# A change to a kernel

A Trainium2 kernel in raw Bass. Each change is traced through the code before it is run; then its result is given, and at the end why.

## The inputs

From the reference program:

~~~python
kernel_name = 'mk_vit_tower_cls_d4_tok_img768_r4_22caa5'
~~~

The reference program's inputs, by name, type and shape:

~~~text
x: float32 [64, 3, 84, 84]
cls_tok: float32 [1, 1, 192]
L0_tok_conv_w: float32 [192, 3, 16, 16]
L0_tok_conv_b: float32 [192]
L0_tok_pos_table: float32 [1024, 192]
L0_attn_qA: float32 [192, 48]
L0_attn_qB: float32 [48, 192]
L0_attn_kA: float32 [192, 48]
L0_attn_kB: float32 [48, 192]
L0_attn_vA: float32 [192, 48]
L0_attn_vB: float32 [48, 192]
L0_attn_o_w: float32 [192, 192]
L0_ffn_gate_w: float32 [192, 32]
L0_ffn_gate_b: float32 [32]
L0_ffn_w1: float32 [32, 192, 768]
L0_ffn_b1: float32 [32, 768]
L0_ffn_w2: float32 [32, 768, 192]
L0_ffn_b2: float32 [32, 192]
L1_attn_qkv_w: float32 [2304, 192]
L1_attn_proj_w: float32 [192, 768]
L1_attn_proj_b: float32 [192]
L1_attn_tab_kv: float32 [30, 64]
L1_attn_tab_kh: float32 [30, 64]
L1_attn_tab_vv: float32 [30, 64]
L1_attn_tab_vh: float32 [30, 64]
L1_ffn_Wg: float32 [192, 8]
L1_ffn_W1: float32 [8, 192, 768]
L1_ffn_b1: float32 [8, 768]
L1_ffn_W2: float32 [8, 768, 192]
L1_ffn_b2: float32 [8, 192]
L2_attn_qkv_w: float32 [576, 192]
L2_attn_proj_w: float32 [192, 192]
L2_attn_proj_b: float32 [192]
L2_attn_rand_matrix: float32 [12, 16, 32]
L2_ffn_ln1_g: float32 [192]
L2_ffn_ln1_b: float32 [192]
L2_ffn_in_w: float32 [576, 192]
L2_ffn_in_b: float32 [576]
L2_ffn_out_w: float32 [192, 192]
L2_ffn_out_b: float32 [192]
L2_ffn_mlp_w1: float32 [192, 768]
L2_ffn_mlp_b1: float32 [768]
L2_ffn_mlp_w2: float32 [768, 192]
L2_ffn_mlp_b2: float32 [192]
L2_ffn_ln2_g: float32 [192]
L2_ffn_ln2_b: float32 [192]
L2_ffn_gate_w: float32 [4, 192]
L2_ffn_gate_b: float32 [4]
L2_ffn_exp_w1: float32 [4, 192, 768]
L2_ffn_exp_b1: float32 [4, 768]
L2_ffn_exp_w2: float32 [4, 768, 192]
L2_ffn_exp_b2: float32 [4, 192]
L3_attn_Wq: float32 [192, 192]
L3_attn_bq: float32 [192]
L3_attn_Wk: float32 [192, 192]
L3_attn_bk: float32 [192]
L3_attn_Wv: float32 [192, 192]
L3_attn_bv: float32 [192]
L3_attn_Wo: float32 [192, 192]
L3_attn_bo: float32 [192]
L3_ffn_g1: float32 [192]
L3_ffn_b1: float32 [192]
L3_ffn_g2: float32 [192]
L3_ffn_b2: float32 [192]
L3_ffn_Wr: float32 [192]
L3_ffn_br: float32 []
L3_ffn_Wq: float32 [192, 192]
L3_ffn_bq: float32 [192]
L3_ffn_Wk: float32 [192, 192]
L3_ffn_bk: float32 [192]
L3_ffn_Wv: float32 [192, 192]
L3_ffn_bv: float32 [192]
L3_ffn_Wo: float32 [192, 192]
L3_ffn_bo: float32 [192]
L3_ffn_Wm: float32 [192, 192]
L3_ffn_bm: float32 [192]
L3_ffn_W1: float32 [192, 768]
L3_ffn_bf1: float32 [768]
L3_ffn_W2: float32 [768, 192]
L3_ffn_bf2: float32 [192]
~~~

## The kernel

This version passes the check below. Parts that the changes do not touch are left out, as marked.

~~~python
import numpy as np
import concourse.bass as bass
from concourse import mybir
from contextlib import ExitStack
F32 = mybir.dt.float32
F32R = mybir.dt.float32r
I32 = mybir.dt.int32
ALU = mybir.AluOpType
ACT = mybir.ActivationFunctionType
AX = mybir.AxisListType
D = 192
DA = 128
# ... lines 13 to 16 left out
TILES = TOK // 128
HID = 768
HC = HID // 128
PIX = 768
BLOCKS = [(0, 3), (3, 3), (6, 3), (9, 4)]
RAW = 2 * HID + HC * D
# ... lines 23 to 28 left out
        self.sem, self.at = sem, at
# ... lines 30 to 39 left out
        self.at, self.n = {}, 0
        for name, width in spec:
            self.at[name] = (self.n, width)
            self.n += width
    def __getitem__(self, name):
        a, w = self.at[name]
        return slice(a, a + w)
    def lo(self, name):
        return self.at[name][0]
SHAPE_COLS = Columns([("ident", 128), ("head16", 6), ("head32", 3), ("head64", 2), ("cos", SLOT), ("sin", SLOT),
                      ("causal", SLOT), ("halfnorm", D), ("rowcol", 10), ("outside", 1), ("order8", 8)])
DATA_COLS = Columns([("L0_b1", 32 * HC), ("L1_b1", 8 * HC), ("L2m_b1", HC), ("L2e_b1", 4 * HC), ("L3_b1", HC),
                     ("L2f_qb", 2), ("L2f_kb", 2), ("L3a_qb", 2), ("L3a_kb", 2), ("L3f_qb", 2), ("L3f_kb", 2),
                     ("L2f_vb", 2), ("L3a_vb", 2), ("L3f_vb", 2),
                     ("L1_ob", 2), ("L2a_ob", 2), ("L2f_ob", 2), ("L3a_ob", 2), ("L3f_ob", 2),
                     ("ln_L2f1", 4), ("ln_L2f2", 4), ("ln_L3f1", 4), ("ln_L3f2", 4),
                     ("L0_g", 64), ("L1_g", 16), ("L2_g", 8), ("L3_r", 4),
                     ("L0_b2", D), ("L1_b2", D), ("L2e_b2", D),
                     ("rand", 2 * D), ("tabk", 40), ("tabv", 64)])
ROW_COLS = Columns([("ones", 128), ("L0_gb", 32), ("L1_gb", 8), ("L2_gb", 4),
                    ("L3_br", 2), ("L2m_b2", D), ("L3_b2", D),
                    ("L3_bo", D), ("L3_bm", D)])
def vit_tower(nc, a, out, stop=99):
    ctx = ExitStack()
    def sb(name, shape, dt=F32, scope=None):
        return (scope or ctx).enter_context(nc.sbuf_tensor(name, shape, dt))
    def pb(name):
        return ctx.enter_context(nc.psum_tensor(name, [128, 512], F32))
    signals = {}
    def signal(name, start=START):
        signals[name] = Signal(ctx.enter_context(nc.semaphore(name)), start)
        return signals[name]
    with ctx:
        h_tok = sb("h_tok", [128, TILES, D])
        y_tok = sb("y_tok", [128, TILES, D])
        n_tok = sb("n_tok", [128, TILES, D])
        feat = sb("feat", [128, 2, TOK])
        XP = TOK + 8
        xa_hi = sb("xa_hi", [128, XP], F32R)
        xa_lo = sb("xa_lo", [128, XP], F32R)
        xb = sb("xb", [128, XP], F32R)
        shp = sb("shp", [128, SHAPE_COLS.n])
        dat = sb("dat", [128, DATA_COLS.n])
        row = sb("row", [1, ROW_COLS.n])
        gate = sb("gate", [128, TILES, 32])
        gate_t = feat[0:32, 1, :]
        gsc = feat[:, 0, :].rearrange("p (k n) -> p k n", k=4)
        stats = sb("stats", [128, TILES, 6])
        mv = sb("mv", [128, TILES, 2])
        rstd = sb("rstd", [128, 4, TILES])
# ... lines 90 to 102 stand in the diff
        pix = sb("pix", [128, PIX // 128, TOK], scope=cv)
        conv_w = sb("conv_w", [128, PIX // 128, D], scope=cv)
# ... lines 105 to 111 stand in the diff
        sb("wp_narrow_low", [128, NARROW], F32R, nr)
        spare_low = sb("spare_low", [128, AW - NARROW], scope=nr)
        nr.close()
        at = ExitStack()
        wp_hi = sb("wp_hi", [128, AW], F32R, at)
        wp_lo = sb("wp_lo", [128, AW], F32R, at)
        xs = sb("xs", [128, 3, 2, 128], F32R, at)
        o_hi = sb("o_hi", [128, 6 * 208], F32R, at)
        o_lo = sb("o_lo", [128, 6 * 208], F32R, at)
        rw = ExitStack()
        wp_raw = sb("wp_raw", [128, AW], scope=rw)
        low = sb("low", [48, 3 * 256 + 5 * D], scope=rw)
        rw.close()
        q_t = sb("q_t", [128, 4 * 424], scope=at)
        k_t = sb("k_t", [128, 4, 416], scope=at)
        k_x = sb("k_x", [128, 12 * 416], scope=at)
        v_x = sb("v_x", [128, 2 * 1536 + 128], scope=at)
        z_t = [sb(f"z_t{j}", [128, 12, SLOT], scope=at) for j in range(2)]
        p_t = [sb(f"p_t{j}", [128, 12, 32], scope=at) for j in range(2)]
        p_x = [sb(f"p_x{j}", [128, 12, 32], scope=at) for j in range(2)]
        o_f = sb("o_f", [128, 2 * 6 * 208], scope=at)
        m12 = sb("m12", [128, 4, 12], scope=at)
        rel = [sb(f"rel{j}", [128, 12, 20], scope=at) for j in range(2)]
        bits = sb("bits", [128, 12, SLOT], scope=at)
        rel_u = sb("rel_u", [128, 2, 12, 5], scope=at)
        rel_a = sb("rel_a", [128, 12, 32], scope=at)
        at.close()
        bank = [pb(f"bank{j}") for j in range(8)]
        pix_in = [ctx.enter_context(nc.semaphore(f"pix_in{c}")) for c in range(PIX // 128)]
        names = ["consts_in", "conv_in", "phase_done", "dve_step", "act_step", "pool_step",
                 "w_in0", "w_in1", "w_split", "h_full", "h_act", "h_split", "y_full", "y_used", "att_in",
                 "job_full", "job_used", "staged", "bd_zero", "bd_full", "qk_ready", "s_full", "s_used", "z_full", "p_full",
                 "px_full", "av_full", "av_used", "t_full", "t_used", "out_done", "bridge", "k_done",
                 "o_split", "it_dve", "holds", "root", "normed", "hi_full", "scale_full", "lo_full", "hi_step", "rel_table", "att_hi", "att_ready"]
        s = {n: signal(n) for n in names}
        s["consts_in"].at = s["w_in0"].at = s["w_in1"].at = s["att_in"].at = s["out_done"].at = s["bridge"].at = 0
        s["phase_done"].at = s["conv_in"].at = 0
        phases = []
        def base(**adds):
            b = {k: signals[k].at for k in adds}
            for k, v in adds.items():
                signals[k].at += v
            return b
        def hold(eng):
            eng.sem_inc(s["holds"].sem, 1)
        def chain(eng, sig, n):
            def link(ins):
# ... lines 159 to 162 left out
        def beside(phase, *others):
            def in_turn(parts):
                def run_parts(eng):
                    for part in parts:
                        part(eng)
                return run_parts
            all_of = (phase,) + others
            return {kind: in_turn([ph[kind] for ph in all_of if kind in ph]) for kind in
                    ("sync", "tensor", "scalar", "vector", "gpsimd") if any(kind in ph for ph in all_of)}
# ... lines 172 to 176 left out
        def conv_phase():
# ... lines 178 to 195 left out
                    pe.wait_ge(s["job_used"].sem, b["job_used"] + t - 7)
# ... lines 197 to 199 left out
            def vector(dve):
                dve.wait_ge(s["consts_in"].sem, 16 * CONSTS)
                for t in range(TILES):
                    dve.wait_ge(s["job_full"].sem, b["job_full"] + t + 1)
                    nc.vector.tensor_tensor(h_tok[:, t, :], bank[t % 8][:, 0:D], tok0[:, t, :],
                                            ALU.add).then_inc(s["job_used"].sem, 1)
            phases.append(dict(tensor=tensor, vector=vector))
        def norm_phase(src, dst, *others):
# ... lines 208 to 234 left out
            phases.append(beside(dict(vector=vector, scalar=scalar), *others))
# ... lines 236 to 240 left out
        def features_phase(src, *others, ln=None, norm_of=None):
            b = base(t_full=4, t_used=4, dve_step=2 * TILES + 4, root=4, normed=4, hi_full=4, scale_full=4, lo_full=4, hi_step=8 if ln else 0)
# ... lines 243 to 245 left out
            def tensor(pe):
                for i, (t0, n) in enumerate(TBLK):
                    if norm_of is not None:
# ... lines 249 to 255 left out
            def scalar(act):
# ... lines 257 to 261 left out
                def normalise(i):
                    t0, n = TBLK[i]
                    act.wait_ge(s["scale_full"].sem, b["scale_full"] + i + 1)
                    for t in range(t0, t0 + n):
                        ins = nc.scalar.activation(src[:, t, :], norm_of[:, t, :], ACT.Identity,
                                                   bias=rstd[:, 3, t:t + 1], scale=rstd[:, 2, t:t + 1])
                    ins.then_inc(s["normed"].sem, 1)
                def high(i):
                    t0, n = TBLK[i]
                    act.wait_ge(s["t_full"].sem, b["t_full"] + i + 1)
                    for part in range(2):
                        src_p = banks(i, n)[part]
                        c = slice(128 * t0, 128 * (t0 + n))
                        for o in ((feat[:, part, c],) if ln else ((xa_hi, xb)[part][:, c],)):
                            if ln:
                                g = DATA_COLS.lo(ln) + part
# ... lines 278 to 282 left out
                if norm_of is not None:
# ... lines 284 to 286 left out
                    normalise(0)
                    root(2)
                    normalise(1)
                    root(3)
                    high(0)
                    normalise(2)
                    normalise(3)
# ... lines 294 to 297 left out
            def vector(dve):
                def statistics(i):
                    t0, n = TBLK[i]
                    first = b["dve_step"] + 2 * t0 + i
                    for t in range(t0, t0 + n):
                        nc.vector.bn_stats(stats[:, t, :], norm_of[:, t, :]).then_inc(s["dve_step"].sem, 1)
# ... lines 304 to 318 left out
                if norm_of is not None:
# ... lines 320 to 327 left out
                for i, (t0, n) in enumerate(TBLK):
# ... lines 329 to 331 left out
                    va, vb = (feat[:, 0, c], feat[64:128, 1, c]) if ln else (pa, pbk[64:128, :])
                    if ln:
# ... lines 334 to 339 left out
            if norm_of is None:
                for name in ("dve_step", "root", "normed", "scale_full", "t_used"):
                    signals[name].at = b[name]
            phases.append(beside(dict(tensor=tensor, scalar=scalar, vector=vector), *others))
# ... lines 344 to 349 left out
        def gates(E, g_col, gb_col, kind):
# ... lines 351 to 364 left out
                pe.wait_ge(s["job_used"].sem, b["job_used"] + 4)
# ... lines 366 to 387 left out
                        .then_inc(s["job_used"].sem, 1)
# ... lines 389 to 404 left out
                dve.wait_ge(s["job_full"].sem, b["job_full"] + 5)
                lg = bank[0][:, 0:TILES * E].rearrange("p (t e) -> p t e", e=E)
                link(nc.vector.tensor_copy(v3(3), lg))
                mx = sml[:, 0:TILES]
                def first_of(eq_src, target, dst):
                    order = shp[:, SHAPE_COLS["order8"]][:, 0:E].unsqueeze(1).to_broadcast(n3)
                    link(nc.vector.tensor_tensor(dst, eq_src, bc(target.unsqueeze(2), n3), ALU.is_equal))
                    link(nc.vector.tensor_tensor(dst, dst, order, ALU.mult))
                    link(nc.vector.tensor_reduce(sml[:, 48:48 + TILES], dst, AX.X, ALU.max))
                    link(nc.vector.tensor_tensor(dst, dst, bc(sml[:, 48:48 + TILES].unsqueeze(2), n3),
                                                 ALU.is_equal))
                link(nc.vector.tensor_reduce(mx, v3(3), AX.X, ALU.max))
                if kind != "top2":
                    link(nc.vector.tensor_tensor(v3(0), v3(3), bc(mx.unsqueeze(2), n3), ALU.subtract))
                    dve.wait_ge(s["act_step"].sem, b["act_step"] + 1)
                    link(nc.vector.tensor_reduce(sml[:, 16:16 + TILES], v3(1), AX.X, ALU.add))
                    link(nc.vector.reciprocal(sml[:, 32:32 + TILES], sml[:, 16:16 + TILES]))
                    inv = bc(sml[:, 32:32 + TILES].unsqueeze(2), n3)
                    if kind == "softmax":
                        link(nc.vector.tensor_tensor(G, v3(1), inv, ALU.mult))
                    else:
                        first_of(v3(3), mx, v3(2))
                        link(nc.vector.tensor_tensor(G, v3(2), inv, ALU.mult))
                else:
                    m2 = sml[:, 64:64 + TILES]
                    first_of(v3(3), mx, v3(2))
                    link(nc.vector.tensor_scalar(v3(1), v3(2), -BIG, None, ALU.mult))
                    link(nc.vector.tensor_tensor(v3(1), v3(1), v3(3), ALU.add))
                    link(nc.vector.tensor_reduce(m2, v3(1), AX.X, ALU.max))
                    link(nc.vector.tensor_copy(v3(3), v3(1)))
                    first = gsc[:, 0, 256:256 + TILES * E].rearrange("p (t e) -> p t e", e=E)
                    link(nc.vector.tensor_copy(first, v3(2)))
                    link(nc.vector.tensor_tensor(gsc[:, 0, 0:TILES], m2, mx, ALU.subtract))
                    dve.wait_ge(s["act_step"].sem, b["act_step"] + 1)
                    e2 = gsc[:, 1, 0:TILES]
                    link(nc.vector.tensor_scalar(sml[:, 16:16 + TILES], e2, 1.0, None, ALU.add))
                    link(nc.vector.reciprocal(sml[:, 32:32 + TILES], sml[:, 16:16 + TILES]))
                    link(nc.vector.tensor_tensor(sml[:, 80:80 + TILES], e2, sml[:, 32:32 + TILES], ALU.mult))
                    first_of(v3(3), m2, v3(2))
                    link(nc.vector.tensor_tensor(v3(2), v3(2), bc(sml[:, 80:80 + TILES].unsqueeze(2), n3),
                                                 ALU.mult))
                    link(nc.vector.tensor_tensor(first, first, bc(sml[:, 32:32 + TILES].unsqueeze(2), n3),
                                                 ALU.mult))
                    link(nc.vector.tensor_tensor(G, first, v3(2), ALU.add))
                assert n[0] == b["dve_step"] + steps
                dve.sem_inc(s["job_full"].sem, 1)
            return dict(tensor=(logits, turn), scalar=(exponents, keep_turned), vector=vector)
# ... lines 452 to 458 stand in the diff
                split_weights(pool, b, 0, 0, 0)
            return dict(sync=sync), dict(gpsimd=gpsimd), b
        def split_weights(pool, b, e, j, i, before_low=None):
            w_in, at = ((s["w_in0"], b["w_in0"]), (s["w_in1"], b["w_in1"]))[j]
            pool.wait_ge(w_in.sem, at + 16 * (i + 1))
            hold(pool)
            r1 = raw[j][:, 0:2 * HID].rearrange("p (k n) -> p k n", k=2)
            r2 = raw[j][:, 2 * HID:RAW].rearrange("p (c n) -> p c n", c=HC)
            nc.gpsimd.tensor_copy(w1_hi[j][:, :, :], r1).then_inc(s["w_split"].sem, 1)
            nc.gpsimd.tensor_copy(w2[j][:, :, 0:D], r2).then_inc(s["w_split"].sem, 1)
            if before_low:
                before_low()
            pool.wait_ge(s["w_split"].sem, b["w_split"] + 4 * e + 1)
            nc.gpsimd.tensor_tensor(w1_lo[j][:, :, :], r1, w1_hi[j][:, :, :].bitcast(F32),
                                    ALU.subtract).then_inc(s["w_split"].sem, 1)
            pool.wait_ge(s["w_split"].sem, b["w_split"] + 4 * e + 2)
            nc.gpsimd.tensor_tensor(w2[j][:, :, D:2 * D], r2, w2[j][:, :, 0:D].bitcast(F32),
                                    ALU.subtract).then_inc(s["w_split"].sem, 1)
        def experts_phase(E, dram, b1_col, b2_col, res, func, weights, gating=None):
            b = base(h_full=24 * E, h_act=24 * E, h_split=24 * E, y_full=TILES * (E + 1),
                     y_used=TILES * (E + 1), dve_step=(24 + TILES) * E)
            b.update(weights)
            w_in = [s["w_in0"], s["w_in1"]]
            STEPS = 24 + TILES
            def is_first(e):
                return isinstance(e, int) and e == 0
            def over_experts(eng, body, first=0):
                body(0, 0, 0)
                if E > 1:
                    body(1, 1, 0)
                    with eng.Fori(0, E // 2 - 1) as i:
                        body(2 * i + 2, 0, i + 1)
                        body(2 * i + 3, 1, i + 1)
            def sync(sp):
                if E > 2:
                    with sp.Fori(0, E // 2 - 1) as i:
                        for j in range(2):
                            sp.wait_ge(s["w_split"].sem, b["w_split"] + 4 * (2 * i + j + 1))
                            sp.dma_start(raw[j][:, :], dram[bass.ds(2 * i + j + 2, 1)]
                                         .rearrange("o p n -> p (o n)")).then_inc(w_in[j].sem, 16)
            def gpsimd(pool):
                def next_weights(e, j, i):
                    pool.wait_ge(s["h_split"].sem, b["h_split"] + 24 * e + 12)
                    def before_low():
                        pool.wait_ge(s["h_split"].sem, b["h_split"] + 24 * e + 24)
                        hold(pool)
                    split_weights(pool, b, e + 1, j, i, before_low)
# ... lines 506 to 510 left out
            def tensor(pe):
# ... lines 512 to 525 left out
                def up(e, j, k):
                    t0, nt = BLOCKS[k]
                    c = slice(128 * t0, 128 * (t0 + nt))
                    for m in range(HC):
# ... lines 530 to 536 left out
                def down(e, j, k):
                    t0, nt = BLOCKS[k]
                    for t in range(nt):
# ... lines 540 to 545 left out
                        for m in range(HC):
                            nc.tensor.matmul(o[:, 0:2 * D], hid_hi[k % 2][:, m, c], w2[j][:, m, :],
                                             start=m == 0, stop=False)
                            ins = nc.tensor.matmul(o[:, 0:D], hid_lo[k % 2][:, m, c], w2[j][:, m, 0:D],
                                                   start=False, stop=m == HC - 1)
# ... lines 551 to 561 left out
            def scalar(act):
# ... lines 563 to 565 left out
                def body(e, j, i):
                    for k, (t0, nt) in enumerate(BLOCKS):
                        for m in range(HC):
# ... lines 569 to 573 left out
                            bias = dat[:, col:col + 1] if E == 1 else dat[:, bass.ds(HC * e + col, 1)]
# ... lines 575 to 580 left out
            def vector(dve):
                if gating:
                    gating["vector"](dve)
                def add_second_biases():
                    for t in range(TILES):
                        dve.wait_ge(s["y_full"].sem, b["y_full"] + t + 1)
                        nc.vector.tensor_tensor(res[:, t, :], bank[t % 4][:, 0:D], res[:, t, :],
                                                ALU.add).then_inc(s["y_used"].sem, 1)
                def split(e, j, k):
# ... lines 590 to 595 left out
                    for m in range(HC):
# ... lines 597 to 599 left out
                        nc.vector.tensor_copy(hid_hi[k % 2][:, m, 0:w], h).then_inc(s["dve_step"].sem, 1)
                        dve.wait_ge(s["dve_step"].sem, b["dve_step"] + STEPS * e + 6 * k + m + 1
                                    + (BLOCKS[k - 1][0] if k > 1 else 0))
                        nc.vector.tensor_tensor(hid_lo[k % 2][:, m, 0:w], h,
                                                hid_hi[k % 2][:, m, 0:w].bitcast(F32),
                                                ALU.subtract).then_inc(s["h_split"].sem, 1)
                def gather(e, j, k):
                    t0, nt = BLOCKS[k]
                    for t in range(t0, t0 + nt):
# ... lines 609 to 612 left out
                        nc.vector.scalar_tensor_tensor(res[:, t, :], o[:, 0:D], g, res[:, t, :], ALU.mult,
# ... lines 614 to 616 left out
                        nc.vector.scalar_tensor_tensor(res[:, t, :], o[:, D:2 * D], g, res[:, t, :], ALU.mult,
                                                       ALU.add).then_inc(s["y_used"].sem, 1)
                def body(e, j, i):
                    split(e, j, 0)
                    if is_first(e):
                        add_second_biases()
                    for k in range(1, 4):
                        split(e, j, k)
# ... lines 625 to 627 left out
            phases.append(dict(tensor=tensor, scalar=scalar, vector=vector, gpsimd=gpsimd, sync=sync))
        def quantise_phase(x):
            b = base(dve_step=10, t_full=1, job_full=1)
            v = x[:, :, :].rearrange("p t d -> p (t d)")
            q = y_tok[:, :, :].rearrange("p t d -> p (t d)")
# ... lines 633 to 656 left out
            phases.append(dict(tensor=tensor, vector=vector))
        def route_phase():
# ... lines 659 to 670 left out
            def sync(sp):
                sp.wait_ge(s["phase_done"].sem, 3 * ROUTE[0])
                sp.dma_start(k_x[0:IMG, 1800:1800 + SLOT * SLOT], a["earlier"]).then_inc(s["bridge"].sem, 16)
                sp.wait_ge(s["job_used"].sem, b["job_used"] + 4)
                sp.dma_start(turn_d[0:1, :], s_row).then_inc(s["bridge"].sem, 16)
                sp.wait_ge(s["bridge"].sem, b["bridge"] + 32)
                sp.dma_start(s26, by_image(0)).then_inc(s["bridge"].sem, 16)
                sp.wait_ge(s["dve_step"].sem, b["dve_step"] + 9)
                sp.dma_start(by_image(1), w26).then_inc(s["bridge"].sem, 16)
                sp.dma_start(by_image(2), m26).then_inc(s["bridge"].sem, 16)
                sp.wait_ge(s["bridge"].sem, b["bridge"] + 80)
                sp.dma_start(w_row, turn_d[1:2, :]).then_inc(s["bridge"].sem, 16)
                sp.dma_start(m_row, turn_d[2:3, :]).then_inc(s["bridge"].sem, 16)
# ... lines 684 to 693 left out
                    pe.wait_ge(s["job_used"].sem, b["job_used"] + (4 if x < 4 else x + 1))
# ... lines 695 to 702 left out
                        .then_inc(s["job_used"].sem, 1)
# ... lines 704 to 737 left out
                            "p (c m t) -> p c m t", c=2, t=SLOT), AX.X, ALU.add).then_inc(s["job_used"].sem, 1)
                        dve.wait_ge(s["job_used"].sem, b["job_used"] + 4 + x + 1)
# ... lines 740 to 746 left out
                        t.then_inc(s["job_used"].sem, 1)
                        dve.wait_ge(s["job_used"].sem, b["job_used"] + 4 + x + 1)
# ... lines 749 to 754 left out
                            .then_inc(s["job_used"].sem, 1)
                        dve.wait_ge(s["job_used"].sem, b["job_used"] + 4 + x + 1)
# ... lines 757 to 762 left out
            phases.append(dict(tensor=tensor, scalar=scalar, vector=vector, sync=sync))
        mask_b = spare_low[:, 0:TOK]
        mask_row = wp_hi[0:1, MIXED_END:MIXED_END + TOK]
        bias_hi, bias_lo = (wp_hi[0:1, MIXED_END + TOK + D * j:MIXED_END + TOK + D * j + D] for j in range(2))
        ROUTE = [0]
        def add_phase(dst, src):
            def vector(dve):
                nc.vector.tensor_tensor(dst[:, :, :], dst[:, :, :], src[:, :, :], ALU.add)
            phases.append(dict(vector=vector))
        def attention_weights(cfg, after):
            cols = 2 * cfg.C + (cfg.no + (2 if cfg.mix else 0)) * D
            low_rank = cfg.low_rank
            b = base(att_in=32 if low_rank else 16, att_hi=1, att_ready=1, pool_step=1, lo_full=0, job_full=10 if low_rank else 0,
                     job_used=10 if low_rank else 0)
            n, QW = 4 * cfg.G * SLOT, 4 * cfg.G * SLOT + 8
            pads = [xs[:, p, :, :].rearrange("p j (m s) -> p (j m) s", s=32)[:, :, SLOT:32] for p in range(3)] + [p[:, :, SLOT:32] for p in p_t] + [v_x[:, :]]
            pads += [q_t[:, 0:cfg.no_q * QW].rearrange("p (c n) -> p c n", n=QW)[:, :, n:QW], rel_a[:, :, 20:32]]
            def sync(sp):
                sp.wait_ge(s["phase_done"].sem, 3 * after)
                if low_rank:
                    sp.dma_start(low[:, :], a[cfg.dram + "_low"]).then_inc(s["att_in"].sem, 16)
                    sp.dma_start(wp_raw[:, 2 * cfg.C:cols], a[cfg.dram]).then_inc(s["att_in"].sem, 16)
                else:
                    sp.dma_start(wp_raw[:, 0:cols], a[cfg.dram]).then_inc(s["att_in"].sem, 16)
            def tensor(pe):
                if not low_rank:
                    return
                pe.wait_ge(s["att_in"].sem, b["att_in"] + 32)
                pe.wait_ge(s["lo_full"].sem, b["lo_full"] + 4)
                for m in range(5):
                    f = (0, 0, 1, 1, 2)[m]
                    for k in range(2):
                        n = 2 * m + k
                        if n >= 4:
                            pe.wait_ge(s["job_used"].sem, b["job_used"] + n - 3)
                        nc.tensor.matmul(bank[n % 4][:, 0:D], low[:, 256 * f + 128 * k:256 * f + 128 * k + 128],
                                         low[:, 768 + D * m:768 + D * m + D], start=True, stop=True)\
                            .then_inc(s["job_full"].sem, 1)
            def scalar(act):
                for m in range(5 if low_rank else 0):
                    for k in range(2):
                        n = 2 * m + k
                        act.wait_ge(s["job_full"].sem, b["job_full"] + n + 1)
                        c = k * cfg.C + D * m
                        nc.scalar.activation(wp_raw[:, c:c + D], bank[n % 4][:, 0:D], ACT.Identity)\
                            .then_inc(s["job_used"].sem, 1)
                act.wait_ge(s["att_in"].sem, b["att_in"] + (32 if low_rank else 16))
                if low_rank:
                    act.wait_ge(s["job_used"].sem, b["job_used"] + 10)
                nc.scalar.activation(wp_hi[:, 0:cols], wp_raw[:, 0:cols], ACT.Identity)\
                    .then_inc(s["att_hi"].sem, 1)
            def gpsimd(pool):
                for m in pads[:-2] + pads[-1:]:
                    nc.gpsimd.memset(m.bitcast(F32) if m.dtype == F32R else m, 0.0)
                pool.wait_ge(s["att_hi"].sem, b["att_hi"] + 1)
                nc.gpsimd.tensor_tensor(wp_lo[:, 0:cols], wp_raw[:, 0:cols], wp_hi[:, 0:cols].bitcast(F32),
                                        ALU.subtract).then_inc(s["pool_step"].sem, 1)
# ... lines 820 to 826 stand in the diff
            W = H * d
            halves = 2 if W > 512 else 1
            HH, WH = H // halves, W // halves
            qk = cfg.qk
            qk_order = sorted(range(len(qk)), key=lambda y: qk[y][0][0] != "k")
            rel_kind = cfg.kind == "rel"
            kq = {"causal": [("qk", 0, 1)], "performer": [("fk", 0, 1)]}.get(cfg.kind, [("k", 0, 1), ("q", 0, 1)])
            if G == 4:
                order = [("qk", 0, 1)] if cfg.kind == "performer" else []
                order += [("exp", 2, 0), ("bd", 1, 0), ("values", 0, 0), ("v", 2, 0), ("scores", 3, 0)] + kq
# ... lines 837 to 853 stand in the diff
            half = len(qk) // 2
            projected = {"qk": qk_order, "k": qk_order[:half], "q": qk_order[half:]}
            jobs = []
            for name, i, g in turns(order):
                if name in projected:
                    jobs += [("qk", i, y) for y in projected[name]]
                elif name in ("fq", "fk"):
                    jobs += [(name, i, c) for c in range(4)]
                elif name == "v":
                    jobs += [("v", G * i + g, v) for v in range(halves)]
                elif name == "scores" and rel_kind:
                    jobs.append(("rel", G * i + g, 0))
                elif name == "mass":
                    jobs.append(("mass", G * i + g, 0))
                elif name == "out":
                    jobs += [("out", i, 0), ("out", i, 1)]
            at = {job: y for y, job in enumerate(jobs)}
            last_qk = ("fq", 3) if cfg.kind == "performer" else ("qk", qk_order[-1])
            def added_back(i, g):
                first, end = n * i // 128, n * (i + 1) // 128
                middle = first + 2 if G == 4 else end
                return range(first, middle) if g == 0 else range(middle, end)
            av_banks, back_banks = ((0, 1), (2, 3)) if G == 4 else ((0, 1, 2), (3,))
            NA, NB = len(av_banks), len(back_banks)
            C = cfg.dve_steps
            b = base(job_full=len(jobs), job_used=len(jobs), staged=3 * 16, bd_zero=1, bd_full=16, k_done=NI, s_full=16,
                     s_used=16, z_full=16, p_full=16, px_full=16, av_full=16 * halves, av_used=16 * halves,
                     o_split=NI, it_dve=C * NI, qk_ready=2 * NI, rel_table=5 * rel_kind, t_full=TILES, t_used=TILES)
            s_free, s_free_at = (s["z_full"], b["z_full"]) if cfg.kind == "softmax" else (s["s_used"], b["s_used"])
            heads = shp[0:R, SHAPE_COLS[{16: "head16", 32: "head32", 64: "head64"}[cfg.R // HCH]]]
            def w_part(w, k, c0, m):
                return w[:, k * cfg.C + c0:k * cfg.C + c0 + m]
            def w_pair(w, c0, m):
                return [w_part(w, 0, c0, m), w_part(w, 1, c0, m)]
            def qcols(c):
                return slice(c * QW, c * QW + n)
            def wo(w, k, c0):
                return w[:, 2 * cfg.C + k * D + c0:2 * cfg.C + k * D + c0 + 128]
            def bank_of(x):
                return bank[6 + x % 2]
            q_turned = spare[0:R, 0:2 * n]
            k_feat = spare[0:R, 0:4 * n]
            squares = spare[0:R, 4 * n:8 * n]
            mixed = wp_hi[:, NARROW:NARROW + 3 * n].rearrange("p (c n) -> p c n", c=3)
            k_flat = k_feat if cfg.kind == "performer" else k_t[0:R, :, :].rearrange("p c n -> p (c n)")
            rel_table = k_x[:, 2560:2816]
            rel_mass = [k_x[:, 2816 + 384 * j:3200 + 384 * j] for j in range(2)]
            def k_chunk(c):
# ... lines 902 to 904 left out
            p_bd = [n_tok[:, :, :].rearrange("p t d -> p (t d)")[:, 104 * H * j:104 * H * (j + 1)]
# ... lines 906 to 909 left out
            def gpsimd(pool):
                nc.gpsimd.memset(n_tok[:, :, :], 0.0).then_inc(s["bd_zero"].sem, 1)
# ... lines 912 to 926 left out
            def tensor(pe):
                pe.wait_ge(s["att_ready"].sem, ready)
                def job(*name):
                    pe.wait_ge(s["job_used"].sem, b["job_used"] + at[name] - 1)
                    return bank_of(at[name])
                def used(*name):
                    pe.wait_ge(s["job_used"].sem, b["job_used"] + at[name] + 1)
                def scores(i, g):
# ... lines 935 to 948 left out
                    ins.then_inc(s["s_full"].sem, 1)
# ... lines 950 to 966 left out
                def values(t, g):
# ... lines 968 to 972 left out
                    for v in range(halves):
# ... lines 974 to 992 left out
                        ins.then_inc(s["av_full"].sem, 1)
# ... lines 994 to 1051 left out
                for name, i, g in turns(order):
# ... lines 1053 to 1060 left out
                    elif name == "scores":
                        scores(i, g)
                        if rel_kind:
                            rel_scores(i, g)
                    elif name == "values":
                        values(G * i + g, g)
                    elif name == "out":
                        project_out(i)
                    elif name == "back":
                        add_back(i, g)
            def scalar(act):
# ... lines 1072 to 1085 left out
                            ins.then_inc(s["job_used"].sem, 1)
# ... lines 1087 to 1094 left out
                        ins.then_inc(s["job_used"].sem, 1)
                    if cfg.kind == "performer":
                        act.wait_ge(s["job_used"].sem, b["job_used"] + at["qk", i, qk_order[-1]] + 1)
# ... lines 1098 to 1107 left out
                            .then_inc(s["job_used"].sem, 1)
                def value_projection(t):
                    j = t % 2
                    for v in range(halves):
                        p = job("v", t, v)[:, 0:WH]
                        if v == 0 and t > 1:
                            act.wait_ge(s["av_full"].sem, b["av_full"] + halves * (t - 1))
# ... lines 1115 to 1125 left out
                        ins.then_inc(s["job_used"].sem, 1)
                def blocks(t, g):
                    act.wait_ge(s["px_full"].sem, b["px_full"] + t + 1)
                    if t > 1:
                        act.wait_ge(s["av_full"].sem, b["av_full"] + halves * (t - 1))
# ... lines 1131 to 1137 left out
                        .then_inc(s["job_used"].sem, 1)
# ... lines 1139 to 1141 left out
                        .then_inc(s["job_used"].sem, 1)
# ... lines 1143 to 1147 left out
                def values(i, g):
# ... lines 1149 to 1153 left out
                    for v in range(halves):
                        act.wait_ge(s["av_full"].sem, b["av_full"] + halves * t + v + 1)
# ... lines 1156 to 1174 left out
                        ins.then_inc(s["job_used"].sem, 1)
                exps = cfg.kind in ("softmax", "rel", "causal")
                for name, i, g in turns(order):
# ... lines 1178 to 1183 left out
                    elif name == "bd":
# ... lines 1185 to 1187 left out
                    elif name == "scores" and rel_kind:
                        rel_scores(G * i + g, g)
                    elif name == "values":
                        values(i, g)
                    elif name == "exp" and exps:
# ... lines 1193 to 1195 left out
            def vector(dve):
# ... lines 1197 to 1204 left out
                def spread(i):
                    if cfg.kind == "causal":
                        dve.wait_ge(s["job_used"].sem, b["job_used"] + at["qk", i, qk_order[-1]] + 1)
# ... lines 1208 to 1218 left out
                        dve.wait_ge(s["job_used"].sem, b["job_used"] + at[last] + 1)
# ... lines 1220 to 1229 left out
                def shift(t, g):
# ... lines 1231 to 1234 left out
                    dve.wait_ge(s["s_full"].sem, b["s_full"] + t + 1)
# ... lines 1236 to 1268 left out
                        dve.wait_ge(s["job_used"].sem, b["job_used"] + at["rel", t, 0] + 1)
# ... lines 1270 to 1299 left out
                def normalise(t, g):
# ... lines 1301 to 1330 left out
                        tick(nc.vector.scalar_tensor_tensor(first, bc(sm.unsqueeze(2), n2), outside,
                                                            bc(p[:, :, 0:1], n2), ALU.mult, ALU.add))
                    dve.wait_ge(s["bd_full"].sem, b["bd_full"] + t - 1)
                    nc.vector.transpose(p_x[j][:, 0:H, :].rearrange("p h s -> p (h s)"),
                                        p_t[j][:, 0:H, :].rearrange("p h s -> p (h s)"))\
                        .then_inc(s["px_full"].sem, 1)
                def split_result(i):
                    o_f = result(i)
                    if i:
                        dve.wait_ge(s["job_used"].sem, b["job_used"] + at["out", i - 1, 1] + 1)
                    dve.wait_ge(s["av_used"].sem, b["av_used"] + halves * G * (i + 1))
                    if cfg.mix:
                        of3 = o_f[:, 0:2 * n].rearrange("p (c n) -> p c n", c=2)
                        link(nc.vector.tensor_tensor(of3, of3, mask_b[:, n * i:n * i + n].unsqueeze(1)
                                                     .to_broadcast([128, 2, n]), ALU.mult))
                        hold(dve)
                        nc.vector.tensor_copy(mixed[:, 0, :], feat[:, 0, n * i:n * i + n])
                        link(nc.vector.tensor_copy(mixed[:, 2, :], feat[:, 1, n * i:n * i + n]))
                        nc.vector.tensor_tensor(mixed[:, 1, :], feat[:, 0, n * i:n * i + n],
                                                mixed[:, 0, :].bitcast(F32), ALU.subtract)
                        nc.vector.tensor_tensor(mixed[64:128, 2, :], feat[64:128, 1, n * i:n * i + n],
                                                mixed[64:128, 2, :].bitcast(F32), ALU.subtract)
                    link(nc.vector.tensor_copy(o_hi[:, 0:no * n], o_f[:, 0:no * n]))
                    if no == 2:
                        nc.vector.tensor_tensor(o_hi[64:128, n:2 * n], o_f[64:128, n:2 * n],
                                                o_hi[64:128, n:2 * n].bitcast(F32), ALU.subtract)
                    m = n if no == 2 else no * n
                    nc.vector.tensor_tensor(o_lo[:, 0:m], o_f[:, 0:m], o_hi[:, 0:m].bitcast(F32), ALU.subtract)\
                        .then_inc(s["o_split"].sem, 1)
                def add_back(i, g):
                    for y in added_back(i, g):
                        dve.wait_ge(s["t_full"].sem, b["t_full"] + y + 1)
                        nc.vector.tensor_tensor(res[:, y, :], bank[back_banks[y % NB]][:, 0:D], res[:, y, :],
                                                ALU.add).then_inc(s["t_used"].sem, 1)
                for name, i, g in turns(dve_order):
                    if name == "spread":
                        spread(i)
                    elif name == "shift":
                        shift(G * i + g, g)
                    elif name == "normalise":
                        normalise(G * i + g, g)
                    elif name == "split":
                        split_result(i)
                    elif name == "back":
                        add_back(i, g)
                assert done[0] == b["it_dve"] + C * NI, (cfg.dram, (done[0] - b["it_dve"]) / NI)
            for name, uses in (("s_used", cfg.kind != "softmax"), ("z_full", cfg.kind in ("softmax", "rel", "causal")),
                               ("p_full", cfg.kind != "performer"),
# ... lines 1379 to 1385 stand in the diff
                    lambda x: 96 * x, 4 * D, 5 * D, 25, scale=32 ** -0.5, low_rank=True)
        l1 = Attention("L1_att", "rel", 12, 64, 2, [(k, c) for k in ("q", "k") for c in range(6)],
                    lambda x: 128 * x, 12 * 128, 18 * 128, 65, scale=0.125, ob="L1_ob", no=6, R=128, NC=6)
        l2a = Attention("L2_att", "performer", dve_steps=17, ob="L2a_ob", NC=4, **std)
        l2f = Attention("L2_fat", "softmax", dve_steps=17, scale=0.25, bias="L2f", vb="L2f_vb", ob="L2f_ob", **std)
# ... lines 1391 to 1418 stand in the diff
        add_phase(h_tok, y_tok)
        norm_phase(h_tok, n_tok, attention_weights(l3a, len(phases)))
        quantise_phase(n_tok)
        features_phase(n_tok)
        attention(l3a, h_tok)
        norm_phase(h_tok, y_tok)
        features_phase(n_tok, ln="ln_L3f1", norm_of=y_tok)
# ... lines 1426 to 1434 stand in the diff
        loads = [(shp[:, :], a["shape_pack"]), (dat[:, :], a["data_pack"]), (row[:, :], a["row_pack"]),
                 (tok0[:, :, :], a["tok0"])]
        CONSTS = len(loads)
        started = [n for n in names if signals[n] and n not in
                   ("consts_in", "conv_in", "w_in0", "w_in1", "att_in", "out_done", "bridge", "phase_done", "holds")]
        def run(eng, kind):
            for n, ph in enumerate(phases):
                if kind in ph:
                    ph[kind](eng)
                if kind != "gpsimd":
                    eng.drain().then_inc(s["phase_done"].sem, 1)
                eng.wait_ge(s["phase_done"].sem, 3 * (n + 1))
        @block.sync
        def _(sp):
            for dst, src in ((conv_w[:, :, :], a["conv_w"]), (conv_row[:, :], a["conv_row"])):
                sp.dma_start(dst, src).then_inc(s["conv_in"].sem, 16)
            for c in range(PIX // 128):
                sp.dma_start(pix[:, c, :], a["pixels"][:, c, :]).then_inc(pix_in[c], 16)
            for dst, src in loads:
                sp.dma_start(dst, src).then_inc(s["consts_in"].sem, 16)
            for ph in phases:
                if "sync" in ph:
                    ph["sync"](sp)
            sp.wait_ge(s["phase_done"].sem, 3 * len(phases))
            sp.dma_start(out, h_tok[:, :, :]).then_inc(s["out_done"].sem, 16)
            sp.wait_ge(s["out_done"].sem, 16)
        @block.gpsimd
        def _(pool):
            for n in started:
                pool.sem_inc(signals[n].sem, START)
            run(pool, "gpsimd")
        @block.scalar
        def _(act):
            run(act, "scalar")
        @block.vector
        def _(dve):
            run(dve, "vector")
        @block.tensor
        def _(pe):
            run(pe, "tensor")
def pad2(w):
    o = np.zeros((128, 2, w.shape[1]), w.dtype)
    o[:, 0] = w[:DA]
    o[:DB, 1] = w[DA:]
    o[DB:, 1] = w[DA:]
    return o
def shape_pack():
# ... lines 1482 to 1508 left out
def expert_pack(w1, w2):
    E = w1.shape[0]
    o = np.zeros((E, 128, RAW), w1.dtype)
    v = o[:, :, :2 * HID].reshape(E, 128, 2, HID)
# ... lines 1513 to 1515 left out
    o[:, :, :2 * HID] = v.reshape(E, 128, 2 * HID)
    o[:, :, 2 * HID:] = w2.reshape(E, HC, 128, D).transpose(0, 2, 1, 3).reshape(E, 128, HC * D)
    return o
def chunked_bias(b):
    return b.reshape(-1, HC, 128).transpose(2, 0, 1).reshape(128, -1)
def layout(i):
# ... lines 1522 to 1541 left out
    for name, gg, bb in (("ln_L2f1", g["L2_ffn_ln1_g"], g["L2_ffn_ln1_b"]), ("ln_L2f2", g["L2_ffn_ln2_g"], g["L2_ffn_ln2_b"]),
                         ("ln_L3f1", g["L3_ffn_g1"], g["L3_ffn_b1"]), ("ln_L3f2", g["L3_ffn_g2"], g["L3_ffn_b2"])):
# ... lines 1544 to 1585 left out
    arrays = {
# ... lines 1587 to 1591 left out
        "L0_exp": expert_pack(g["L0_ffn_w1"], g["L0_ffn_w2"]),
        "L1_exp": expert_pack(g["L1_ffn_W1"], g["L1_ffn_W2"]),
        "L2_mlp": expert_pack(g["L2_ffn_mlp_w1"][None], g["L2_ffn_mlp_w2"][None]),
        "L2_exp": expert_pack(g["L2_ffn_exp_w1"], g["L2_ffn_exp_w2"]),
        "L3_mlp": expert_pack(g["L3_ffn_W1"][None], g["L3_ffn_W2"][None]),
# ... lines 1597 to 1632 left out
~~~

## The check

Each version is built for the chip and then run in the instruction-level simulator with its race detector on. The run must end, and the outputs must be finite and agree with the reference within bounds. A version can fail by a data race, a semaphore race, a deadlock, NaN or inf, wrong values, a read of memory that it has not written, or a refusal by the build. The simulator fills memory that was never written with NaN and refuses most reads of bytes that still belong to an earlier tile. The race detector takes semaphore waits and drains, with what follows from them, as order. Queue order serves between TensorE's matmuls and transposes, except in the row-tile case below; on another engine it does not order a compute instruction's write after an earlier compute instruction's read, whatever the distance. It also counts as data races, when nothing orders them, two engines on one PSUM bank and 32-partition quadrant, reads included; two matmuls from different row tiles of one tiling mode into one bank and quadrant; and two Pool instructions in which different Q7 cores both read or both write the same 16 partitions, the cores being counted from each operand's start partition. A wait on an engine's compute instruction covers its earlier compute instructions. Most reads of SBUF or PSUM bytes last written under another tensor's name are refused, padding included.

## Change 1, to the kernel above

~~~diff
--- before.py
+++ after.py
@@ -90,13 +90,18 @@
         sml = sb("sml", [128, 160])
         gw_hi = sb("gw_hi", [128, 2, 32], F32R)
         gw_lo = sb("gw_lo", [128, 2, 32], F32R)
+        AW, NARROW, MIXED_END = 5760, 2304, 3584
+        XS = 3 * 2 * 128
+        RAW_AT = 2 * AW + XS + 2 * 6 * 208
         ex = ExitStack()
-        raw = [sb(f"raw{j}", [128, RAW], scope=ex) for j in range(2)]
         w1_hi = [sb(f"w1_hi{j}", [128, 2, HID], F32R, ex) for j in range(2)]
         w1_lo = [sb(f"w1_lo{j}", [128, 2, HID], F32R, ex) for j in range(2)]
         w2 = [sb(f"w2_{j}", [128, HC, 2 * D], F32R, ex) for j in range(2)]
+        hid_hi = [sb("hid_hi0", [128, HC, 512], F32R, ex)]
+        sb("ex_pad", [128, RAW_AT - 4 * 2 * HID - 4 * HC * D - HC * 512], scope=ex)
+        raw = [sb(f"raw{j}", [128, RAW], scope=ex) for j in range(2)]
         hid = [sb(f"hid{j}", [128, 512], scope=ex) for j in range(3)]
-        hid_hi = [sb(f"hid_hi{j}", [128, HC, 512], F32R, ex) for j in range(2)]
+        hid_hi.append(sb("hid_hi1", [128, HC, 512], F32R, ex))
         hid_lo = [sb(f"hid_lo{j}", [128, HC, 512], F32R, ex) for j in range(2)]
         ex.close()
         cv = ExitStack()
@@ -105,7 +110,6 @@
         tok0 = sb("tok0", [128, TILES, D], scope=cv)
         conv_row = sb("conv_row", [1, TOK + D], scope=cv)
         cv.close()
-        AW, NARROW, MIXED_END = 5760, 2304, 3584
         nr = ExitStack()
         sb("wp_narrow", [128, NARROW], F32R, nr)
         spare = sb("spare", [128, AW - NARROW], scope=nr)
@@ -452,7 +456,7 @@
         def expert_weights(E, dram, after):
             b = base(w_split=4 * E, w_in0=16 * ((E + 1) // 2), w_in1=16 * (E // 2))
             def sync(sp):
-                sp.wait_ge(s["phase_done"].sem, 3 * after)
+                sp.wait_ge(s[after[0]].sem, after[1])
                 for e in range(min(E, 2)):
                     sp.dma_start(raw[e][:, :], dram[e]).then_inc((s["w_in0"], s["w_in1"])[e].sem, 16)
             def gpsimd(pool):
@@ -820,7 +824,7 @@
                 pool.wait_ge(s["pool_step"].sem, b["pool_step"] + 1)
                 nc.gpsimd.memset(pads[-2], 0.0).then_inc(s["att_ready"].sem, 1)
             return dict(sync=sync, tensor=tensor, scalar=scalar, gpsimd=gpsimd)
-        def attention(cfg, res):
+        def attention(cfg, res, *others):
             G, R, NC, HCH, H, d, no = cfg.G, cfg.R, cfg.NC, cfg.HCH, cfg.H, cfg.d, cfg.no
             NI, n = IMG // (4 * G), 4 * G * SLOT
             QW = n + 8
@@ -837,17 +841,17 @@
                 order += [("exp", 3, 0), ("bd", 2, 0), ("values", 1, 0), ("v", 3, 0)]
                 order += [("fq", 0, 1)] if cfg.kind == "performer" else []
                 order += [("out", 0, -1), ("scores", 0, 1), ("bd", 3, 0), ("exp", 0, 1), ("values", 2, 0), ("v", 0, 1),
-                          ("back", 0, -1), ("scores", 1, 1), ("exp", 1, 1), ("bd", 0, 1), ("values", 3, 0),
+                          ("back", 0, -1), ("scores", 1, 1), ("bd", 0, 1), ("exp", 1, 1), ("values", 3, 0),
                           ("v", 1, 1), ("back", 1, -1), ("scores", 2, 1)]
                 dve_order = [("normalise", 1, 0), ("split", 0, -1), ("shift", 3, 0), ("normalise", 2, 0),
-                             ("spread", 0, 1), ("normalise", 3, 0), ("back", 0, -1), ("shift", 0, 1),
-                             ("back", 1, -1), ("shift", 1, 1), ("normalise", 0, 1), ("shift", 2, 1)]
+                             ("spread", 0, 1), ("normalise", 3, 0), ("shift", 0, 1), ("normalise", 0, 1),
+                             ("back", 0, -1), ("shift", 1, 1), ("back", 1, -1), ("shift", 2, 1)]
             else:
                 order = [("k", 0, 1), ("bd", 0, 0), ("mass", 0, 0), ("q", 0, 1), ("scores", 0, 1), ("values", 0, 0),
                          ("v", 0, 1), ("out", 0, -1), ("bd", 1, 0), ("mass", 1, 0), ("exp", 0, 1), ("scores", 1, 1),
                          ("values", 1, 0), ("v", 1, 1), ("back", 0, -1), ("exp", 1, 1)]
                 dve_order = [("normalise", 0, 0), ("split", 0, -1), ("spread", 0, 1), ("normalise", 1, 0),
-                             ("shift", 0, 1), ("back", 0, -1), ("shift", 1, 1)]
+                             ("shift", 0, 1), ("shift", 1, 1), ("back", 0, -1)]
             def turns(steps):
                 return [(name, i + ahead, g) for i in range(-1, NI + 1) for name, g, ahead in steps
                         if 0 <= i + ahead < NI]
@@ -1379,7 +1383,7 @@
                                ("qk_ready", cfg.kind == "performer")):
                 if not uses:
                     signals[name].at = b[name]
-            phases.append(dict(tensor=tensor, scalar=scalar, vector=vector, gpsimd=gpsimd))
+            phases.append(beside(dict(tensor=tensor, scalar=scalar, vector=vector, gpsimd=gpsimd), *others))
         qk4 = [("q", 0), ("q", 1), ("k", 0), ("k", 1)]
         std = dict(H=12, d=16, G=4, qk=qk4, qcol=lambda x: 96 * x, vcol=2 * D, C=3 * D)
         l0 = Attention("L0_att", "causal", 6, 32, 4, [(k, c) for k in ("q", "qr", "k", "kr") for c in range(2)],
@@ -1391,28 +1395,30 @@
         l3a = Attention("L3_att", "log2", dve_steps=41, bias="L3a", vb="L3a_vb", ob="L3a_ob", **std)
         l3f = Attention("L3_fat", "softmax", dve_steps=19, scale=0.25, bias="L3f", vb="L3f_vb", ob="L3f_ob", mix=True,
                      **std)
+        def scores_done():
+            return "s_full", signals["s_full"].at + 16
         conv_phase()
         features_phase(n_tok, attention_weights(l0, 1), norm_of=h_tok)
-        load, split, w = expert_weights(32, a["L0_exp"], len(phases) + 1)
-        attention(l0, h_tok)
-        features_phase(n_tok, load, split, norm_of=h_tok)
+        load, split, w = expert_weights(32, a["L0_exp"], scores_done())
+        attention(l0, h_tok, load)
+        features_phase(n_tok, split, norm_of=h_tok)
         g = gates(32, "L0_g", "L0_gb", "softmax")
         experts_phase(32, a["L0_exp"], "L0_b1", "L0_b2", h_tok, ACT.Gelu, w, g)
         features_phase(n_tok, attention_weights(l1, len(phases)), norm_of=h_tok)
-        load, split, w = expert_weights(8, a["L1_exp"], len(phases) + 1)
-        attention(l1, h_tok)
-        features_phase(n_tok, load, split, norm_of=h_tok)
+        load, split, w = expert_weights(8, a["L1_exp"], ("av_full", signals["av_full"].at + 2 * 14))
+        attention(l1, h_tok, load)
+        features_phase(n_tok, split, norm_of=h_tok)
         g = gates(8, "L1_g", None, "top1")
         experts_phase(8, a["L1_exp"], "L1_b1", "L1_b2", h_tok, ACT.Silu, w, g)
         features_phase(n_tok, attention_weights(l2a, len(phases)), norm_of=h_tok)
         attention(l2a, h_tok)
         norm_phase(h_tok, y_tok, attention_weights(l2f, len(phases)))
         features_phase(n_tok, ln="ln_L2f1", norm_of=y_tok)
-        load, split, w = expert_weights(1, a["L2_mlp"], len(phases) + 1)
-        attention(l2f, y_tok)
-        features_phase(y_tok, load, split)
+        load, split, w = expert_weights(1, a["L2_mlp"], scores_done())
+        attention(l2f, y_tok, load)
+        features_phase(y_tok, split)
         experts_phase(1, a["L2_mlp"], "L2m_b1", "L2m_b2", y_tok, ACT.Gelu, w)
-        load, split, w = expert_weights(4, a["L2_exp"], len(phases))
+        load, split, w = expert_weights(4, a["L2_exp"], ("phase_done", 3 * len(phases)))
         features_phase(n_tok, load, split, ln="ln_L2f2", norm_of=y_tok)
         g = gates(4, "L2_g", "L2_gb", "top2")
         experts_phase(4, a["L2_exp"], "L2e_b1", "L2e_b2", y_tok, ACT.Gelu, w, g)
@@ -1426,9 +1432,9 @@
         ROUTE[0] = len(phases)
         route_phase()
         phases.append(attention_weights(l3f, len(phases)))
-        load, split, w = expert_weights(1, a["L3_mlp"], len(phases) + 1)
-        attention(l3f, y_tok)
-        features_phase(n_tok, load, split, ln="ln_L3f2", norm_of=y_tok)
+        load, split, w = expert_weights(1, a["L3_mlp"], scores_done())
+        attention(l3f, y_tok, load)
+        features_phase(n_tok, split, ln="ln_L3f2", norm_of=y_tok)
         experts_phase(1, a["L3_mlp"], "L3_b1", "L3_b2", y_tok, ACT.Gelu, w)
         add_phase(h_tok, y_tok)
         block = ctx.enter_context(nc.Block())
~~~

### Trace

**Step 1. The hunks.**
- Layout: `AW, NARROW, MIXED_END` move up. `RAW_AT` is new. In scope `ex`, `hid_hi0` and `ex_pad` go before `raw`, and `hid_hi1` follows `hid`.
- `expert_weights`: the `sync` wait becomes `after[0]`, `after[1]`.
- `attention` takes `*others` and passes them through `beside`.
- G == 4 order: `bd(0,1)` goes before `exp(1,1)`. On the Vector queue `normalise(0,1)` moves to just after `shift(0,1)`, and the backs move.
- Other order: `back(0,-1)` goes after `shift(1,1)`.
- - Callers: loads ride on the attention phase, gated by `s_full` + 16 or `av_full` + 28; the one gated by `phase_done` stays on the features phase.

**Step 2. Addresses in scope ex (floats per partition).** RAW = 1536 + 1152 = 2688. RAW_AT = 11520 + 768 + 2496 = 14784. `w1_hi` ends at 3072, `w1_lo` at 6144, `w2` at 10752 and `hid_hi0` at 13824. `ex_pad` is 14784 - 6144 - 4608 - 3072 = 960, which is positive. `raw0` is 14784..17472, `raw1` ends at 20160, `hid` at 21696, `hid_hi1` at 24768 and `hid_lo` at 30912.

Scope `at`: `wp_hi`, `wp_lo`, `xs`, `o_hi`, `o_lo` end at 14784. Then `q_t` ends at 16480, `k_t` at 18144, `k_x` at 23136, `v_x` at 26336, `z_t` at 26960, `p_t` at 27728, `p_x` at 28496 and `o_f` at 30992; the rest ends at 32336. `at` is the larger scope, so the peak does not grow. During attention the loads touch only `q_t`, `k_t` and `k_x[:, 0:2016]`. `wp_raw` (14784..20544) lies there too.

**Step 3. Is wp_raw finished when the load lands?** The scalar copy and the Pool subtract read it in the phase before. The Pool then waits `pool_step`, zeroes the `q_t` padding and increments `att_ready`. TensorE begins attention with `pe.wait_ge(s["att_ready"].sem, ready)`. Anything after an attention matmul is after those reads and that memset.

**Step 4. Does s_full + 16 mean the last reader of q_t, k_t, k_x is done?** `scores_done()` is evaluated before `attention` calls `base`, so the number is that attention's start plus 16. For l0, l2f and l3f, NI = 4 and G = 4, giving 16 scores, each with one `ins.then_inc(s["s_full"].sem, 1)`. Matmuls complete in program order by the Trainium skill's TensorE page, and a wait on a compute instruction covers that engine's earlier compute instructions, so all score reads are behind it. The projections that write `q_t` and `k_t`, and `spread`, feed those scores: the last `spread` is i = 3, before `shift(0,1)` of that turn. Later work is `v`, `shift`, `exp`, `normalise`, `bd`, `values`, `split`, `out` and `back`, whose printed lines use `p_x`, `n_tok`, `o_f`, `mixed` and `res` among others. `mixed` lies in `wp_hi`, below 14784. The bodies of `scores` and `spread` are left out; nothing printed contradicts this.

**Step 5. l1 and av_full + 28.** W = 768, so halves = 2, NI = 8, G = 2. Count 28 is the end of `values` for t = 13. In turn i = 6 TensorE issues `scores` t = 14, `values` t = 12, `scores` t = 15 with `rel_scores` directly after it, then `values` t = 13. So 28 covers both the score and the relative-score reads of `q_t`; `s_full` would have missed the latter. Turn 7 still has `mass` and `values` work, which uses `rel_table = k_x[:, 2560:2816]` and `rel_mass` from 2816. `raw1` stops at `k_x` column 2016, so these are clear.

**Step 6. Can the SP queue hang?** The load follows that attention's own weight DMA in phase order: the weights are in the features, norm or separate phase before. Nothing in attention needs a later SP instruction. `beside` collects a `sync` key from `others`, so the load is kept. `L2_exp` keeps `("phase_done", 3 * len(phases))`, the same value as before.

**Step 7. Splits.** The Pool writes `w1_hi`, `w2` and so on over `wp_hi` and `wp_lo`. Could that overlap attention? `split` stays in the features phase, and `run` has the Pool wait `phase_done` for 3 * (n + 1) first. In the other direction, the next `wp_raw` DMA waits for all earlier phases; the Pool does not increment `phase_done`, but TensorE consumed its last split before draining. No gap there.

**Step 8. Stale names.** The `hid_lo` end moves from 29952 to 30912, newly dirtying `o_f` columns 1456..2416. The old layout already dirtied `o_f` columns 0..1456, which holds any first result buffer, and `value` outputs fill it before `split_result` reads. `m12` and later start at 30992, untouched. The `q_t`, `xs`, `p_t`, `v_x` pads are memset again per attention. Whether `result(i)` alternates at 1248 is in a left-out line.

**Step 9. G == 4 order by hand.** Turn -1: Vector does `spread(0)`, `shift(0)`, `normalise(0)`, `shift(1)`, `shift(2)`. ScalarE does `exp(0)`, `bd(0)`, `exp(1)`. `normalise(0)` needs `exp(0)`, which needs `shift(0)`; `bd(0)` needs `normalise(0)`'s `px_full`; `exp(1)` needs `shift(1)`. No cycle.

Middle turn, i = 1: `normalise` t = 8 waits `bd_full` for t = 6, and ScalarE issued `bd(2,0)` before `exp(0,1)`. `bd` t = 8 waits `av_full` for t = 6, whose `values(2,0)` TensorE issues after `scores(0,1)` and before its back. The swap does not change the `jobs` list, since `bd` and `exp` add no jobs.

Backs: Vector's `back(0,-1)` now waits behind `normalise(0,1)`, which depends on TensorE's `scores(0,1)` and TensorE work before it, all earlier than TensorE's back. Group 1 for i = 3 is tiles 11 and 12, needing tiles 9 and 10 used, from `back(0,-1)` before it. In turn 4 Vector has only `split` and backs left. No deadlock shows.

**Step 10. Reused buffers under the new order.** `shift(t)` rewrites `z_t[t % 2]`: `shift(1,1)` comes after `normalise(3,0)` and `shift(2,1)` after `normalise(0,1)`, so each follows the wait on the exponent of t - 2. `exp(1,1)` writes after `shift(1,1)`, itself after `normalise(3,0)`. `p_x` is guarded by `dve.wait_ge(s["bd_full"].sem, b["bd_full"] + t - 1)`. Vector tick counts per turn are unchanged, so the assertion on `done[0]` holds. The inner scratch of `shift` is left out.

**Step 11. l1 order.** `shift(1,1)` directly after `shift(0,1)` needs TensorE `scores(1,1)` and its rel job, both before TensorE's back. ScalarE reaches its rel copy after `exp(0,1)`, which needs only `shift(0,1)`. With one back bank, TensorE stalls in back until Vector adds, and Vector gets there. Turns -1 and 0 already ran these shifts adjacent, since `back` was skipped.

**Step 12. Weighing.** No fault was met. The riskiest access is the DMA into `raw` over `q_t`, `k_t` and `k_x` while attention still runs; it is closed by `sp.wait_ge(s[after[0]].sem, after[1])` with counts that TensorE reaches after its last score read, and by `RAW_AT` placing `raw` clear of the weights. What remains is in left-out scratch lines. The forecast is a pass.

Verdict before the run: it passes the check (chance of passing: 86 in 100).

### Result

The version passed the check. It also gave the right result on a Trainium2 chip.

## Why change 1 passed

A near version failed with a data race:

~~~text
RaceCondition: Single-core race (core 0)
WRITE(raw0) without proper synchronization with prior op READ(q_t) which is PE instruction #11535, but this WRITE is only synchronized with PE instructions through #11534. The current op is SDMA packets on HWDGE queue of SP (qSPDynamicHW) engines 0,1,2,3,4,5,6,7,8,9,10,11,12,13,14,15 (#47 on engine 0).
Prior Instruction I-18164 :  PE Matmult wait:S[job_used]>=313 out=[dt.float32@bank7_set:[[512, 32], [1, 40]]] in=[dt.float32@dat_set+1372:[[1476, 128], [1, 40]], dt.float32@q_t_set+104:[[1696, 128], [1, 32]]] start_tensor_calc=True stop_tensor_calc=True tile_size=(128, 32) tile_position=(0, 0) 
[cut]
~~~

From that version to this one:

~~~diff
--- before.py
+++ after.py
@@ -1406,5 +1406,5 @@
         experts_phase(32, a["L0_exp"], "L0_b1", "L0_b2", h_tok, ACT.Gelu, w, g)
         features_phase(n_tok, attention_weights(l1, len(phases)), norm_of=h_tok)
-        load, split, w = expert_weights(8, a["L1_exp"], scores_done())
+        load, split, w = expert_weights(8, a["L1_exp"], ("av_full", signals["av_full"].at + 2 * 14))
         attention(l1, h_tok, load)
         features_phase(n_tok, split, norm_of=h_tok)
~~~

The weak place is `raw`, which now lies over `q_t`, `k_t` and the start of `k_x`, while its DMA starts during attention. What orders the DMA is `sp.wait_ge(s[after[0]].sem, after[1])`, so the count must be reached only after the last matmul that reads those tensors.

For l1 (`rel`), `scores(i, g)` is followed by `rel_scores(i, g)`, and only `scores` is printed incrementing `s_full`. The near version used `scores_done()`, that is `s_full` + 16. Its message shows the DMA into `raw0` ordered with TensorE through #11534, while Matmult #11535, reading 32 columns of `q_t` with `dat` into `bank7`, came after. That 40-column matmul fits the `tabk` width and is the l1 relative-score job.

With halves = 2, `av_full` + 28 is met by the values of t = 13, issued in turn 6 after `rel_scores` of t = 15. The rule is the checker's: a wait on an engine's compute instruction covers its earlier compute instructions, not later ones. The skill's TensorE page has matmuls completing in program order.

For l0, l2f and l3f no relative scores follow, so `s_full` + 16 suffices. The later l1 jobs touch `k_x` from 2560, beyond `raw1`'s end at column 2016.

The trace in hindsight. Step 5 decided it: it saw that `s_full` would miss the relative-score read and that 28 covers it; the near message confirms the first, and the pass bears out the second. Recounted: `raw0` starts at 14784 and `raw1` ends at 20160, so column 2016 of `k_x`; 14 × 2 = 28. Step 3's "in the phase before" is false for l2f, whose `attention_weights` run in the norm phase, two phases before its attention; that is still earlier, so the step's conclusion holds.

Step 8 is true in "The old layout already dirtied `o_f` columns 0..1456": `o_f` spans 28496 to 30992 and the old end was 29952, so the columns are right, but "`value` outputs fill it before `split_result` reads" rests on left-out lines. So do step 4 for `scores` and `spread` and step 10 for `shift`'s scratch. The pass settles these doubts for the simulator, and the chip run gave the right result.

To carry over. When a DMA into reused SBUF is gated on a semaphore count instead of a phase end, find on each engine the last instruction that reads or writes the old bytes in every variant, and check that the compute instruction making the count is that one, is issued after it on that engine (if it is itself a compute instruction), or is ordered after it by waits or drains.
